# A change to a kernel

A Trainium2 kernel in raw Bass. Each change is traced through the code before it is run; then its result is given, and at the end why.

## The inputs

From the reference program:

~~~python
kernel_name = 'mk_gnn_resnorm_d2_gnn_r32_5a5948'
~~~

The reference program's inputs, by name, type and shape:

~~~text
x: float32 [3125, 32]
src: int32 [103125]
dst: int32 [103125]
edge_attr_16: float32 [103125, 16]
L0_gnn_Wf1: float32 [80, 64]
L0_gnn_bf1: float32 [64]
L0_gnn_Wf2: float32 [64, 64]
L0_gnn_bf2: float32 [64]
L0_gnn_Wn1: float32 [64, 64]
L0_gnn_bn1: float32 [64]
L0_gnn_Wn2: float32 [64, 32]
L0_gnn_bn2: float32 [32]
L1_gnn_W: float32 [64, 32]
L1_gnn_b: float32 [32]
~~~

## The kernel

This version passes the check below. Parts that the changes do not touch are left out, as marked.

~~~python
import concourse.bass as bass
from concourse import mybir
from contextlib import ExitStack
P = 128
N, F = 3125, 32
E, FE = 103125, 16
HID = 64
NB = 25
NP = NB * P
NPS = NP + P
PAD_NODE = N
TRASH = N + 1
CHUNKS = [(j, min(4, NB - j)) for j in range(0, NB, 4)]
G = 4
GS = 6
CS = G * GS
ES = CS * P
NS = -(-E // ES)
NG = NS * GS
EP = NS * ES
HW = HID + 1
SW = F + 1
# ... lines 23 to 30 stand in the diff
ELAST = E - (NS - 1) * ES
FULLE, RESTE = ELAST // CS, ELAST % CS
assert TRASH + P <= NPS and FULLX * NB == N and NS * CS % TC == 0
def build(nc, x, src, dst, ea, Wf1, bf1, Wf2, bf2, Wn1, bn1, Wn2, bn2, W, b, out):
    fp32, i32, u32 = mybir.dt.float32, mybir.dt.int32, mybir.dt.uint32
    u16, bf16 = mybir.dt.uint16, mybir.dt.bfloat16
    ALU, ACT, AX = mybir.AluOpType, mybir.ActivationFunctionType, mybir.AxisListType.X
    ds = bass.ds
    SRC, DST = 0, 1
    ctx = ExitStack()
    with ctx:
        def sb(name, shape, dt=fp32):
            return ctx.enter_context(nc.sbuf_tensor(name, shape, dt))
        def pb(name, shape):
            return ctx.enter_context(nc.psum_tensor(name, shape, fp32))
        def sem(name):
            return ctx.enter_context(nc.semaphore(name))
# ... lines 48 to 53 left out
        xparts = sb("xparts", [P, NB, XW], bf16)
# ... lines 55 to 62 left out
        tables = shared[:, 0:NB * 4 * HID].rearrange("p (j f) -> p j f", j=NB)
        parts = shared[:, 0:G * NB * HW].rearrange("p (t j f) -> p t j f", t=G, j=NB)
        hid_win_sum = sb("hid_win_sum", [HW, NP])
        nei_part_sum = shared[0:XW + 1, 0:NP]
        nei_win_sum = shared[0:SW, NP:2 * NP]
        Wends = sb("Wends", [F + 1, 4 * HID])
# ... lines 69 to 79 left out
        row_no = sb("row_no", [P, P])
        col_no = sb("col_no", [P, 1])
        trash = sb("trash", [P, 1])
        below = sb("below", [P, P])
        ident = sb("ident", [P, P])
        ones = sb("ones", [P, 1])
        zrow = sb("zrow", [P, (NB + 1) * HW])
        ends = [sb(f"ends{i}", [P, NS, CS], i32) for i in range(2)]
        base_in = sb("base_in", [P, NS], i32)
        base_i = sb("base_i", [P, NS], i32)
        base = sb("base", [P, NS])
# ... lines 91 to 97 stand in the diff
        ea_in = [sb(f"ea_in{r}", [P, G, FE]) for r in range(R)]
# ... lines 99 to 121 stand in the diff
        nT, uT, fT = two(spare[0], 2 * F + 1, 0), two(spare[0], HID + 1, 8 * P), two(spare[0], HID, 16 * P)
        xT, hT = two(spare[1], F + 1, 0), two(spare[1], HW, 8 * P)
        cat = zrow[:, 0:NB * 2 * F].rearrange("p (j f) -> p j f", j=NB)
        ps_pre = [pb(f"ps_pre{i}", [P, 512]) for i in range(2)]
        ps_dd = [[pb(f"ps_dd{i}_{j}", [P, 512]) for j in range(2)] for i in range(2)]
# ... lines 127 to 132 stand in the diff
        s_zero = sem("zeros_made")
        s_const = sem("constants_made")
        s_chain = sem("vector_chain")
        s_xT = sem("xT_made")
        s_xTc = sem("xT_copied")
        s_rows = sem("rows_made")
        s_rowsd = sem("rows_copied_by_dve")
        s_rowsa = sem("rows_copied_by_act")
# ... lines 141 to 144 left out
        s_xp = sem("x_parts_ready")
# ... lines 146 to 151 stand in the diff
        s_win_in = sem("win_rows_landed")
        s_bc = [sem(f"ends_bc_landed{i}") for i in range(2)]
# ... lines 154 to 156 left out
        s_prep = sem("prep_ready")
        s_T = sem("eaT_made")
        s_Tc = sem("eaT_copied")
# ... lines 160 to 165 stand in the diff
        s_one1 = sem("l1_one_hots_made")
        s_xg1 = sem("l1_features_gathered")
        s_xg1c = sem("l1_features_copied")
        s_hid = sem("hid_ready")
        s_B = sem("hid_used")
# ... lines 171 to 173 left out
        s_win_free = sem("ps_win_free")
# ... lines 175 to 184 left out
        s_link1 = sem("l1_prep_chain")
        s_prep1 = sem("l1_prep_ready")
        s_B1 = sem("l1_rows_used")
        s_sums1 = sem("l1_sums_ready")
        s_sums1_free = sem("l1_sums_free")
        s_put1 = [sem(f"l1_scattered{c}") for c in range(G)]
        s_win1_free = sem("l1_ps_win_free")
# ... lines 192 to 202 stand in the diff
        @block.sync
        def _(sp):
# ... lines 205 to 229 left out
            def program(windows):
# ... lines 231 to 245 left out
                def load_supertile(s):
# ... lines 247 to 250 left out
                    for side in range(2):
                        sp.dma_start(ends_bc[side][:, ds(s % 2, 1), :].rearrange("p a e -> p (a e)"),
                                     bc_rows(side, s)).then_inc(s_bc[side], 16)
# ... lines 254 to 260 stand in the diff
                load_supertile(0)
                with sp.Fori(0, NS - 1) as s:
# ... lines 263 to 269 left out
                sp.dma_start(x1_table.rearrange("(p j) f -> p j f", j=NB), x1[:, :, :]).then_inc(s_x1t, 16)
# ... lines 271 to 282 stand in the diff
                        sp.wait_ge(s_put1[t], 16 * (1 + NG))
                        sp.dma_start(parts[:, t, :, 0:SW], nei_sum[t][0:NP, :].rearrange("(p j) f -> p j f", j=NB)).then_inc(s_parts1, 16)
# ... lines 285 to 293 left out
        def _(pool):
# ... lines 295 to 305 left out
            def program(windows):
# ... lines 307 to 314 left out
                def gather(m, o):
                    pool.wait_ge(s_idx, m + 1)
                    pool.nop(nofuse=True)
                    for side in sides:
                        for c in range(G):
                            pool.indirect_dma_start(
                                out=got[side][:, o % depth, c, :], out_offset=None, in_=row_table[side],
                                in_offset=bass.IndirectOffsetOnAxis(ap=get_idx[side][o % depth][:, c:c + 1], axis=0))\
                                .then_inc(s_got[side][o % depth][c], 16)
                def scatter(n, g):
# ... lines 325 to 329 left out
                    for j, side in enumerate(sides):
                        for c in range(G):
# ... lines 332 to 334 left out
                            pool.indirect_dma_start(
                                out=hid_sum[c], in_=sums[side][:, g % 2, c, :], in_offset=None,
# ... lines 337 to 349 stand in the diff
                    for g in range(GS):
                        step(s, g, gather, scatter)
# ... lines 352 to 356 left out
                def gather1(m, o):
                    pool.wait_ge(s_idx1, m + 1)
                    pool.nop(nofuse=True)
                    for c in range(G):
                        pool.indirect_dma_start(
                            out=got1[:, o % depth, c, 0:F], out_offset=None, in_=x1_table,
                            in_offset=bass.IndirectOffsetOnAxis(ap=get_idx[SRC][o % depth][:, c:c + 1], axis=0))\
                            .then_inc(s_got1[o % depth][c], 16)
                def scatter1(n, g):
# ... lines 366 to 370 left out
                    for c in range(G):
                        pool.indirect_dma_start(
# ... lines 373 to 380 stand in the diff
                for g in range(GS):
                    step(NS - 1, g, gather1, None if windows else scatter1)
            with pool.If(fast == 1):
                program(True)
            with pool.Else():
# ... lines 386 to 398 stand in the diff
            for c in range(G):
# ... lines 400 to 404 left out
            act.dma_start(bn1s[:, :], bn1.rearrange("(n a) -> n a", a=1)).then_inc(s_w, 16)
            act.dma_start(Wn2b[0:HID, :], Wn2).then_inc(s_w, 16)
# ... lines 407 to 425 stand in the diff
                    nc.scalar.activation(ends_T[side][:, 4 * h:4 * h + 4, :],
                                         (ps_pre[0], ps_pre[1])[h][0:TC, :].rearrange("r (t p) -> r t p", t=4), ACT.Copy).then_inc(s_endsTc, 1)
            act.wait_ge(s_flag, 1)
            fast = act.value_load(flag[0:1, 0:1], min_val=0, max_val=1)
            def program(windows):
# ... lines 431 to 436 left out
                def relu(n, s, g):
# ... lines 438 to 440 left out
                    else:
                        act.wait_ge(s_pre, n + 1)
                        before = ps_pre[g % 2][:, :]
# ... lines 444 to 452 stand in the diff
                    for side in sides:
                        last = nc.scalar.activation(
                            sums[side][:, g % 2, :, :],
                            ps_dd[side][g % 2][:, 0:G * HW].rearrange("p (c f) -> p c f", c=G), ACT.Copy)
# ... lines 457 to 470 stand in the diff
                for g in range(GS):
                    step(NS - 1, g)
                for t in range(NC + 2):
# ... lines 474 to 478 left out
                    if 2 <= t:
                        q = t - 2
                        w = CHUNKS[q][1] * P
                        act.wait_ge(s_n[4], q + 1)
# ... lines 483 to 511 stand in the diff
                act.wait_ge(s_sq, 2)
                nc.scalar.activation(stat[:, 2, :], stat[:, 1, :], ACT.Sqrt, bias=eps[:, 0:1], scale=1.0 / F).then_inc(s_sqd, 1)
# ... lines 514 to 518 left out
        def _(dve):
# ... lines 520 to 525 left out
            v.memset(ends[DST][:, NS - 1, :], PAD_NODE)
            v.memset(ends[SRC][:, NS - 1, :], PAD_NODE)
            v.memset(xn[96:P, :, :], 0.0)
            v.memset(Cblk[:, :, :], 0.0)
            v.memset(zrow[:, :], 0.0).then_inc(s_zero, 1)
            v.memset(xT[F:F + 1, :, :], 1.0)
            v.memset(ones[:, :], 1.0)
            v.memset(eps[:, :], EPS)
            v.memset(xg[:, :, XW:XW + 1], 1.0)
# ... lines 535 to 550 left out
            for side in range(2):
                v.tensor_copy(ends_f[side][:, :], ends[side][:, :, :].rearrange("p s c -> p (s c)")).then_inc(s_endsf, 1)
# ... lines 553 to 558 stand in the diff
            flat = local[:, :, :].rearrange("p s c -> p (s c)")
# ... lines 560 to 581 left out
            def program(windows):
# ... lines 583 to 590 left out
                def col(side, s, g):
# ... lines 592 to 627 stand in the diff
                    dve.wait_ge(s_pre, n + 1)
# ... lines 629 to 634 left out
                    if not windows:
                        ins.then_inc(s_a, 1)
                        dve.wait_ge(s_a, n + 1)
# ... lines 638 to 661 stand in the diff
                        copy_idx(s, o, which, signal)
                    elif not (isinstance(s, int) and s == NS - 1):
# ... lines 664 to 672 stand in the diff
# ... lines 673 to 675 left out
# ... lines 676 to 691 stand in the diff
                link(v.tensor_tensor(parts[:, 2, :, :], parts[:, 2, :, :], parts[:, 3, :, :], ALU.add))
# ... lines 693 to 721 left out
                if windows:
# ... lines 723 to 747 stand in the diff
                        prep1(n + 1, s, g + 1)
# ... lines 749 to 756 stand in the diff
                win1_sums = [(nei_win_sum, ps_win, SW), (nei_part_sum, ps_dd[SRC][1], XW + 1)]
# ... lines 758 to 769 stand in the diff
                                      ps_pre[h][:, 0:nj * SW].rearrange("p (j f) -> p j f", j=nj)).then_inc(s_m[1], 1)
# ... lines 771 to 792 left out
# ... lines 793 to 799 stand in the diff
                for j in range(nj):
# ... lines 801 to 806 stand in the diff
                pe.wait_ge(s_xTc, q + 1)
# ... lines 808 to 830 left out
            def program(windows):
# ... lines 832 to 847 left out
                def pre(n, s, g):
# ... lines 849 to 859 left out
# ... lines 860 to 890 stand in the diff
# ... lines 891 to 893 left out
                    for side in sides:
                        for c in range(G):
                            h0 = HW * (1 - side)
# ... lines 897 to 909 stand in the diff
# ... lines 910 to 926 left out
                for t in range(NC + 3):
# ... lines 928 to 942 left out
                    if t >= 3:
# ... lines 944 to 947 left out
                        for j in range(CHUNKS[q][1]):
                            last = nc.tensor.matmul((ps_eaT, ps_win)[q % 2][:, j * F:(j + 1) * F], uT[:, q % 2, j * P:(j + 1) * P],
# ... lines 950 to 963 stand in the diff
                    o = mine.index(g)
                    for c in range(G):
                        pe.wait_ge(s_got1[o % depth][c], 16 * (s * (len(mine) // depth) + o // depth + 1))
                    for c in range(G):
                        if windows:
                            last = nc.tensor.matmul(ps_win[0:SW, 0:P], got1[:, o % depth, c, :], in_win[:, g % R, c, :],
                                                    start=o == 0 and c == 0, stop=g == mine[-1] and c == G - 1)
                        else:
                            last = nc.tensor.matmul(ps_dd[DST][g % 2][:, c * SW:(c + 1) * SW], same[DST][:, g % R, c, :],
                                                    got1[:, o % depth, c, :], start=True, stop=True)
                    last.then_inc(s_B1, 1)
# ... lines 975 to 986 stand in the diff
                    part_cols = nei_part_sum.rearrange("f (p j) -> f j p", j=NB)
# ... lines 988 to 1015 left out
_OUTS = [((N, F), 'float32')]
def kernel(**inputs):
# ... lines 1018 to 1023 left out
    for name in _INS:
        a = _np.ascontiguousarray(inputs[name])
        arrays[f"in_{name}_dram"] = a
        args.append(nc.dram_tensor(f"in_{name}_dram", a.shape, _mybir.dt.from_np(a.dtype), kind="ExternalInput").ap())
    for i, (shape, dtype) in enumerate(_OUTS):
        dt = _mybir.dt.from_np(_np.dtype(dtype))
        args.append(nc.dram_tensor(f"out_{i}_dram", shape, dt, kind="ExternalOutput").ap())
    build(nc, *args)
    r = _run(nc, [arrays], core_ids=[0])
    got = tuple(r.results[0][f"out_{i}_dram"] for i in range(len(_OUTS)))
    return got[0]
~~~

## The check

Each version is built for the chip and then run in the instruction-level simulator with its race detector on. The run must end, and the outputs must be finite and agree with the reference within bounds. A version can fail by a data race, a semaphore race, a deadlock, NaN or inf, wrong values, a read of memory that it has not written, or a refusal by the build. The simulator fills memory that was never written with NaN and refuses most reads of bytes that still belong to an earlier tile.

## Change 1, to the kernel above

~~~diff
--- before.py
+++ after.py
@@ -23,8 +23,10 @@
 R = 3
 PARTS = 3
 XW = PARTS * F
-BY_PE = (3, 5)
-HALF = 13
+BY_PE = (4, 5)
+WIDE = len(BY_PE) * G * P
+HOT = 12
+PIECES = {GS - 1: range(0, 7), 0: range(7, 13), 1: range(13, 19), 2: range(19, NB)}
 TC = 102
 EPS = 1e-5
 FULLX = N // NB
@@ -91,7 +93,10 @@
         base_p = sb("base_p", [P, NS])
         local = sb("local", [P, NS, CS])
         ends_f = [sb(f"ends_f{i}", [P, NS * CS]) for i in range(2)]
-        ends_T = [sb(f"ends_T{i}", [TC, NS * CS // TC, P], u16) for i in range(2)]
+        xs_room = sb("xs_room", [P, WIDE])
+        xs = xs_room[0:XW, :]
+        ends_T = [xs_room[0:TC, :].bitcast(u16)[:, i * EP // TC:(i + 1) * EP // TC].rearrange("r (t p) -> r t p", p=P)
+                  for i in range(2)]
         reach = sb("reach", [P, 4])
         flag = sb("flag", [1, 1], i32)
         ends_bc = [sb(f"ends_bc{i}", [P, 2, ES], u16) for i in range(2)]
@@ -99,23 +104,27 @@
         win_rows = sb("win_rows", [P, 2, 2 * HID])
         get_idx = [[sb(f"get_idx{i}_{r}", [P, G], u32) for r in range(4)] for i in range(2)]
         put_idx = [[sb(f"put_idx{i}_{r}", [P, G], u32) for r in range(GS)] for i in range(2)]
-        got = [sb("got_src", [P, 4, G, 2 * HID]), sb("got_dst", [P, R, G, 2 * HID])]
+        one_of = sb("one_of", [P, HOT, WIDE], bf16)
+        no_hots = one_of[:, :, :].rearrange("p j e -> p (j e)").bitcast(fp32)
+        def ring(at, depth, width):
+            return no_hots[:, at:at + depth * G * width].rearrange("p (r c f) -> p r c f", r=depth, c=G)
+        got = [sb("got_src", [P, 4, G, 2 * HID])[:, :, :, :], ring(0, R, 2 * HID)]
         got1 = sb("nei_rows", [P, 4, G, SW])
-        one_of = sb("one_of", [P, NB, G * P], bf16)
-        xs = sb("xs", [XW, G * P])
-        xg = sb("xg", [P, G, XW + 1], bf16)
-        in_win_b = sb("in_win_b", [P, 2, G, P], bf16)
-        same = [sb(f"same{i}", [P, R, G, P]) for i in range(2)]
+        xg = sb("xg", [P, WIDE // P, XW + 1], bf16)
+        in_win_b = sb("in_win_b", [P, len(BY_PE), G, P], bf16)
+        apart = [sb(f"apart{i}", [P, G, P]) for i in range(2)]
+        trash_shift = [sb(f"trash_shift{i}", [P, NS, CS]) for i in range(2)]
+        base_before = sb("base_before", [P, NS + 1], i32)
+        same = [sb("same_src", [P, R, G, P])[:, :, :, :], ring(R * G * 2 * HID, R, P)]
         earlier = sb("earlier", [P, G, P])
         dup = sb("dup", [P, G])
         shift = sb("shift", [P, G])
-        loc = sb("loc", [P, R, G])
         in_win = sb("in_win", [P, R, G, P])
         in_winT = sb("in_winT", [P, R, G, P])
         eaT = sb("eaT", [G * FE, 2, P])
         pre_sum = sb("pre_sum", [P, 2, G * 2 * HID])
         hid = sb("hid", [P, 2, G, 2 * HW])
-        sums = [sb(f"sums{i}", [P, 2, G, HW]) for i in range(2)]
+        sums = [sb("sums_src", [P, 2, G, HW])[:, :, :, :], ring(R * G * (2 * HID + P), 2, HW)]
         spare = [ends_bc[i][:, :, :].rearrange("p a e -> p (a e)").bitcast(fp32) for i in range(2)]
         def two(room, rows, at):
             return room[0:rows, at:at + 8 * P].rearrange("k (a n) -> k a n", a=2)
@@ -127,6 +136,7 @@
         ps_eaT = pb("ps_eaT", [P, 512])
         ps_win = pb("ps_win", [P, 512])
         s_w = sem("weights_in")
+        s_we = sem("first_weights_in")
         s_x = sem("x_in")
         s_ends = sem("ends_in")
         s_iota = sem("iotas_made")
@@ -146,6 +156,7 @@
         s_tab = sem("row_tables_written")
         s_far = sem("reach_counted")
         s_reach = sem("reach_made")
+        s_winz = sem("window_banks_zeroed")
         s_fold = sem("fold_zeroed")
         s_flag = sem("flag_made")
         s_ea = [sem(f"ea_landed{r}") for r in range(R)]
@@ -160,6 +171,10 @@
         s_pre = sem("pre_made")
         s_a = sem("add_chain")
         s_add = sem("pre_summed")
+        s_apart = sem("distances_made")
+        s_mask = sem("masks_made")
+        s_apart1 = sem("l1_distances_made")
+        s_mask1 = sem("l1_masks_made")
         s_one = sem("one_hots_made")
         s_xg = sem("features_gathered")
         s_xgc = sem("features_copied")
@@ -192,11 +207,11 @@
         s_parts1 = sem("l1_sums_in")
         s_m = [sem(f"l1_node_step{i}") for i in range(10)]
         s_out = sem("out_written")
-        W_DMAS = 4 + 4 + 2 * G + 2 + 1 + 1 + 2 + 2 + 2 * PARTS
+        W_DMAS = 2 * G + 2 + 1 + 1 + 2 + 2 + 2 * PARTS
         NC = len(CHUNKS)
         def plan(windows):
             mine = [g for g in range(GS) if not (windows and g in BY_PE)]
-            return mine, (4 if len(mine) == 4 else 3)
+            return mine, (4 if windows else 3)
         def bc_rows(side, s):
             return ends_list[side][ds(s * ES, ES)].rearrange("(a n) -> a n", a=1).to_broadcast([P, ES])
         block = ctx.enter_context(nc.Block())
@@ -254,7 +269,7 @@
                 def supertile(s, first=False):
                     for g in range(GS):
                         load_ea(s * GS + g, s, g)
-                        if g == R and not (isinstance(s, int) and s == NS - 1):
+                        if g == 1 and not (isinstance(s, int) and s == NS - 1):
                             sp.wait_ge(s_pre, s * GS + 1)
                             sp.wait_ge(s_prep, s * GS + 1)
                             load_supertile(s + 1)
@@ -271,12 +286,13 @@
                 again = SRC if windows else DST
                 sp.wait_ge(s_n[7], NC)
                 if windows:
-                    sp.wait_ge(s_one, len(BY_PE) * NS * NB)
+                    sp.wait_ge(s_one, NS * NB)
                 sp.dma_start(ends_bc[again][:, 0, :], bc_rows(again, 0)).then_inc(s_bc[again], 16)
                 with sp.Fori(1, NS) as s:
-                    sp.wait_ge(s_prep1, (s - 1) * GS + 2)
                     if windows:
-                        sp.wait_ge(s_one1, (s - 1) * len(BY_PE) * NB + 1)
+                        sp.wait_ge(s_one1, (s - 1) * NB + 1)
+                    else:
+                        sp.wait_ge(s_mask1, (s - 1) * GS + 1)
                     sp.dma_start(ends_bc[again][:, ds(s % 2, 1), :].rearrange("p a e -> p (a e)"), bc_rows(again, s)).then_inc(s_bc[again], 16)
                 if not windows:
                     for t in range(G):
@@ -337,13 +353,14 @@
                                 out_offset=bass.IndirectOffsetOnAxis(ap=put_idx[side][g][:, c:c + 1], axis=0),
                                 compute_op=ALU.add).then_inc(s_put[c], 16)
                 pool.sem_inc(s_sums_free, 1)
-                gather(0, 0)
-                gather(1, 1)
+                lead = depth - 1
+                for o in range(lead):
+                    gather(o, o)
                 def step(s, g, gather, scatter):
                     if g in mine:
                         o = mine.index(g)
-                        if not (isinstance(s, int) and o + 2 >= k_mine):
-                            gather(s * k_mine + o + 2, (o + 2) % k_mine)
+                        if not (isinstance(s, int) and o + lead >= k_mine):
+                            gather(s * k_mine + o + lead, (o + lead) % k_mine)
                     if scatter:
                         scatter(s * GS + g, g)
                 with pool.Fori(0, NS - 1) as s:
@@ -373,8 +390,8 @@
                             out=nei_sum[c], in_=sums[DST][:, g % 2, c, 0:SW], in_offset=None,
                             out_offset=bass.IndirectOffsetOnAxis(ap=put_idx[DST][g][:, c:c + 1], axis=0),
                             compute_op=ALU.add).then_inc(s_put1[c], 16)
-                gather1(0, 0)
-                gather1(1, 1)
+                for o in range(lead):
+                    gather1(o, o)
                 with pool.Fori(0, NS - 1) as s:
                     for g in range(GS):
                         step(s, g, gather1, None if windows else scatter1)
@@ -386,13 +403,26 @@
                 program(False)
         @block.scalar
         def _(act):
+            def copy_xT(q):
+                act.wait_ge(s_xT, q + 1)
+                w = CHUNKS[q][1] * P
+                nc.scalar.activation(xT[0:F, q % 2, 0:w], (ps_eaT, ps_win)[q % 2][0:F, 0:w], ACT.Copy).then_inc(s_xTc, 1)
+            both = Wf1[0:2 * F, :].rearrange("(k r) f -> r k f", k=2)
+            act.dma_start(Wends[0:F, 0:2 * HID].rearrange("r (k f) -> r k f", k=2), both).then_inc(s_we, 16)
+            for k in range(2):
+                act.dma_start(Wends[0:F, (2 + k) * HID:(3 + k) * HID], Wf1[F * (1 - k):F * (2 - k), :]).then_inc(s_we, 16)
             act.wait_ge(s_zero, 1)
-            for k in range(4):
-                r = F * (k in (1, 2))
-                act.dma_start(Wends[0:F, k * HID:(k + 1) * HID], Wf1[r:r + F, :]).then_inc(s_w, 16)
             for k in range(2):
-                act.dma_start(Wends[F:F + 1, k * HID:(k + 1) * HID], bf1.rearrange("(a n) -> a n", a=1)).then_inc(s_w, 16)
-                act.dma_start(Wends[F:F + 1, (2 + k) * HID:(3 + k) * HID], zrow[0:1, 0:HID]).then_inc(s_w, 16)
+                act.dma_start(Wends[F:F + 1, k * HID:(k + 1) * HID], bf1.rearrange("(a n) -> a n", a=1)).then_inc(s_we, 16)
+            copy_xT(0)
+            for q, (j0, nj) in enumerate(CHUNKS):
+                if q + 1 < NC:
+                    copy_xT(q + 1)
+                if nj > 2:
+                    act.wait_ge(s_rows, q + 1)
+                    nc.scalar.activation(tables[:, j0 + 2:j0 + nj, :],
+                                         (ps_pre[1], ps_dd[SRC][1])[q % 2][:, 0:(nj - 2) * 4 * HID]
+                                         .rearrange("p (j f) -> p j f", f=4 * HID), ACT.Copy).then_inc(s_rowsa, 1)
             for t in range(PARTS):
                 for k in range(2):
                     act.dma_start(Wsrc[t * F:(t + 1) * F, k * HID:(k + 1) * HID], Wf1[F * (1 - k):F * (2 - k), :]).then_inc(s_w, 16)
@@ -407,19 +437,6 @@
             act.dma_start(Wn2b[HID:HID + 1, :], bn2.rearrange("(a n) -> a n", a=1)).then_inc(s_w, 16)
             act.dma_start(Wb[0:2 * F, :], W).then_inc(s_w, 16)
             act.dma_start(Wb[2 * F:2 * F + 1, :], b.rearrange("(a n) -> a n", a=1)).then_inc(s_w, 16)
-            def copy_xT(q):
-                act.wait_ge(s_xT, q + 1)
-                w = CHUNKS[q][1] * P
-                nc.scalar.activation(xT[0:F, q % 2, 0:w], (ps_eaT, ps_win)[q % 2][0:F, 0:w], ACT.Copy).then_inc(s_xTc, 1)
-            copy_xT(0)
-            for q, (j0, nj) in enumerate(CHUNKS):
-                if q + 1 < NC:
-                    copy_xT(q + 1)
-                if nj > 2:
-                    act.wait_ge(s_rows, q + 1)
-                    nc.scalar.activation(tables[:, j0 + 2:j0 + nj, :],
-                                         (ps_pre[1], ps_dd[SRC][1])[q % 2][:, 0:(nj - 2) * 4 * HID]
-                                         .rearrange("p (j f) -> p j f", f=4 * HID), ACT.Copy).then_inc(s_rowsa, 1)
             for side in range(2):
                 for h in range(2):
                     act.wait_ge(s_endsT, 2 * side + h + 1)
@@ -444,9 +461,35 @@
                     nc.scalar.activation(
                         hid[:, g % 2, :, :].rearrange("p c (k f) -> p c k f", k=2)[:, :, :, 0:HID],
                         before.rearrange("p (c k f) -> p c k f", c=G, k=2), ACT.Relu).then_inc(s_hid, 1)
-                def copy_xs(s, g):
-                    act.wait_ge(s_xg, s * len(BY_PE) + BY_PE.index(g) + 1 + 1)
-                    nc.scalar.activation(xs[:, :], ps_dd[DST][0][0:XW, :], ACT.Copy).then_inc(s_xgc, 1)
+                def copy_xs(s):
+                    act.wait_ge(s_xg, HOT + (s + 1) * NB)
+                    for k in range(len(BY_PE)):
+                        nc.scalar.activation(xs[:, k * G * P:(k + 1) * G * P], ps_dd[DST][k][0:XW, :], ACT.Copy).then_inc(s_xgc, 1)
+                def col(side, s, g, c):
+                    return ends_f[side][:, :].rearrange("p (s c) -> p s c", s=NS)[:, ds(s, 1), g * G + c:g * G + c + 1].rearrange("p a c -> p (a c)")
+                def equal(jobs, n, distance, made):
+                    for k, (to, scalars, others) in enumerate(jobs):
+                        for c in range(G):
+                            last = nc.scalar.activation(apart[k][:, c, :], others(c), ACT.Abs, bias=scalars(c), scale=-1.0)
+                        last.then_inc(distance, 1)
+                    for k, (to, scalars, others) in enumerate(jobs):
+                        act.wait_ge(distance, n * len(jobs) + k + 1)
+                        last = nc.scalar.activation(to, apart[k][:, :, :], ACT.Relu, bias=ones[:, 0:1], scale=-1.0)
+                    last.then_inc(made, 1)
+                def job_same(side, s, g):
+                    return (same[side][:, g % R, :, :], lambda c: col(side, s, g, c),
+                            lambda c: ends_bc[side][:, ds(s % 2, 1), (g * G + c) * P:(g * G + c + 1) * P].rearrange("p a q -> p (a q)"))
+                def job_window(to, s, g):
+                    return (to, lambda c: local[:, ds(s, 1), g * G + c:g * G + c + 1].rearrange("p a c -> p (a c)"),
+                            lambda c: row_no[:, :])
+                def masks(n, s, g):
+                    act.wait_ge(s_B, n + 1)
+                    for side in sides:
+                        act.wait_ge(s_bc[side], 16 * (s + 1))
+                    jobs = [job_same(side, s, g) for side in sides]
+                    if windows:
+                        jobs.append(job_window(in_win[:, g % R, :, :], s, g))
+                    equal(jobs, n, s_apart, s_mask)
                 def copy_sums(n, g):
                     act.wait_ge(s_B, R + n + 1)
                     act.wait_ge(s_sums_free, n + 1)
@@ -457,14 +500,19 @@
                     last.then_inc(s_sums, 1)
                 copy_eaT(0, 0)
                 copy_eaT(1, 1)
+                masks(0, 0, 0)
+                masks(1, 0, 1)
                 def step(s, g):
                     n = s * GS + g
-                    if g + 1 < GS and g + 1 not in mine:
-                        copy_xs(s, g + 1)
+                    more = not (isinstance(s, int) and g + 2 >= GS)
+                    if windows and g == BY_PE[0] - 1:
+                        copy_xs(s)
                     relu(n, s, g)
-                    if not (isinstance(s, int) and g + 2 >= GS):
+                    if more:
                         copy_eaT(n + 2, (g + 2) % GS)
                     copy_sums(n, g)
+                    if more:
+                        masks(n + 2, s + (g + 2) // GS, (g + 2) % GS)
                 with act.Fori(0, NS - 1) as s:
                     for g in range(GS):
                         step(s, g)
@@ -483,29 +531,43 @@
                         nc.scalar.activation(uT[0:HID, q % 2, 0:w], ps_dd[1][q % 2][0:HID, 0:w], ACT.Relu, bias=bn1s[:, 0:1]).then_inc(s_n[5], 1)
                 act.wait_ge(s_sq, 1)
                 nc.scalar.activation(stat[:, 2, :], stat[:, 1, :], ACT.Sqrt, bias=eps[:, 0:1], scale=1.0 / F).then_inc(s_sqd, 1)
+                def masks1(n, s, g):
+                    act.wait_ge(s_B1, n + 1)
+                    if windows:
+                        to = in_win[:, g % R, :, :] if g in mine else in_win_b[:, BY_PE.index(g), :, :]
+                        equal([job_window(to, s, g)], n, s_apart1, s_mask1)
+                    else:
+                        act.wait_ge(s_bc[DST], 16 * (s + 1 + NS))
+                        equal([job_same(DST, s, g)], n, s_apart1, s_mask1)
+                def copy_sums1(n, g):
+                    act.wait_ge(s_B1, R + n + 1)
+                    act.wait_ge(s_sums1_free, n + 1)
+                    nc.scalar.activation(
+                        sums[DST][:, g % 2, :, 0:SW],
+                        ps_dd[DST][g % 2][:, 0:G * SW].rearrange("p (c f) -> p c f", c=G), ACT.Copy).then_inc(s_sums1, 1)
+                def copy_xg(s):
+                    act.wait_ge(s_xg1, HOT + (s + 1) * NB)
+                    act.wait_ge(s_B1, R + s * GS + 1)
+                    for k in range(len(BY_PE)):
+                        nc.scalar.activation(xg[:, k * G:(k + 1) * G, 0:XW],
+                                             ps_dd[DST][k][:, 0:G * XW].rearrange("p (c f) -> p c f", c=G), ACT.Copy).then_inc(s_xg1c, 1)
                 if not windows:
                     act.sem_inc(s_sums1, 2)
-                    def copy_sums1(n, g):
-                        act.wait_ge(s_B1, R + n + 1)
-                        act.wait_ge(s_sums1_free, n + 1)
-                        nc.scalar.activation(
-                            sums[DST][:, g % 2, :, 0:SW],
-                            ps_dd[DST][g % 2][:, 0:G * SW].rearrange("p (c f) -> p c f", c=G), ACT.Copy).then_inc(s_sums1, 1)
-                    with act.Fori(0, NS) as s:
-                        for g in range(GS):
-                            copy_sums1(s * GS + g, g)
-                if windows:
-                    def copy_xg(s, g):
-                        act.wait_ge(s_xg1, s * len(BY_PE) + BY_PE.index(g) + 1 + 1)
-                        if g == BY_PE[0]:
-                            act.wait_ge(s_B1, R + s * GS + 1)
-                        else:
-                            act.wait_ge(s_B1, R + s * GS + BY_PE[0] + 1)
-                        nc.scalar.activation(xg[:, :, 0:XW], ps_dd[DST][BY_PE.index(g)][:, 0:G * XW].rearrange("p (c f) -> p c f", c=G),
-                                             ACT.Copy).then_inc(s_xg1c, 1)
-                    with act.Fori(0, NS) as s:
-                        for g in BY_PE:
-                            copy_xg(s, g)
+                masks1(0, 0, 0)
+                masks1(1, 0, 1)
+                def step1(s, g):
+                    n = s * GS + g
+                    if windows and g == BY_PE[0] - 1:
+                        copy_xg(s)
+                    if not windows:
+                        copy_sums1(n, g)
+                    if not (isinstance(s, int) and g + 2 >= GS):
+                        masks1(n + 2, s + (g + 2) // GS, (g + 2) % GS)
+                with act.Fori(0, NS - 1) as s:
+                    for g in range(GS):
+                        step1(s, g)
+                for g in range(GS):
+                    step1(NS - 1, g)
                 for q, (j0, nj) in enumerate(CHUNKS):
                     act.wait_ge(s_m[3], q + 1)
                     nc.scalar.activation(nT[0:2 * F, q % 2, 0:nj * P], ps_pre[q % 2][0:2 * F, 0:nj * P], ACT.Copy).then_inc(s_m[4], 1)
@@ -553,6 +615,10 @@
             v.memset(hid_win_sum[:, :], 0.0)
             link(v.tensor_scalar(base[:, :], base_in[:, :], float(NP - P), None, ALU.min))
             v.tensor_copy(base_i[:, :], base[:, :])
+            v.memset(base_before[:, 0:1], 0)
+            v.tensor_copy(base_before[:, 1:NS + 1], base[:, :])
+            for side in range(2):
+                v.tensor_scalar(trash_shift[side][:, :, :], ends[side][:, :, :], -1.0, trash[:, 0:1], ALU.mult, ALU.add)
             v.tensor_scalar(base_p[:, :], base[:, :], col_no[:, 0:1], None, ALU.add)
             link(v.tensor_tensor(local[:, :, :], ends[DST][:, :, :],
                                  base[:, :].rearrange("p (s a) -> p s a", a=1).to_broadcast([P, NS, CS]), ALU.subtract))
@@ -592,36 +658,29 @@
                     return ends[side][:, ds(s, 1), g * G:(g + 1) * G].rearrange("p a c -> p (a c)")
                 def bcast(side, s, g):
                     return ends_bc[side][:, ds(s % 2, 1), g * G * P:(g + 1) * G * P].rearrange("p a (c q) -> p (a c) q", q=P)
-                def wide(small):
-                    return small.rearrange("p (c a) -> p c a", a=1).to_broadcast([P, G, P])
                 def rows(small):
                     return small.rearrange("p (a q) -> p a q", a=1).to_broadcast([P, G, P])
+                def cols(array, s, g):
+                    return array[:, ds(s, 1), g * G:(g + 1) * G].rearrange("p a c -> p (a c)")
                 def dedup(side, s, g, after):
-                    after(v.tensor_tensor(same[side][:, g % R, :, :], bcast(side, s, g), wide(col(side, s, g)), ALU.is_equal))
                     after(v.tensor_tensor(earlier[:, :, :], same[side][:, g % R, :, :], rows(below[:, :]), ALU.mult))
-                    v.tensor_scalar(shift[:, :], col(side, s, g), -1.0, trash[:, 0:1], ALU.mult, ALU.add)
                     after(v.tensor_reduce(out=dup[:, :], in_=earlier[:, :, :], axis=AX, op=ALU.max))
-                    after(v.tensor_tensor(shift[:, :], shift[:, :], dup[:, :], ALU.mult))
+                    after(v.tensor_tensor(shift[:, :], cols(trash_shift[side], s, g), dup[:, :], ALU.mult))
                     return v.tensor_tensor(put_idx[side][g][:, :], shift[:, :], col(side, s, g), ALU.add)
-                def in_window(s, g, after, to):
-                    after(v.tensor_scalar(loc[:, g % R, :], col(DST, s, g), base[:, ds(s, 1)], None, ALU.subtract))
-                    return v.tensor_tensor(to, rows(row_no[:, :]), wide(loc[:, g % R, :]), ALU.is_equal)
-                LINKS = 4 + 1 if windows else 2 * 4
+                LINKS = 3 * len(sides)
                 def prep(n, s, g):
                     count = [0]
                     def after(ins):
                         count[0] += 1
                         ins.then_inc(s_link, 1)
                         dve.wait_ge(s_link, n * LINKS + count[0])
-                    for side in range(2):
-                        dve.wait_ge(s_bc[side], 16 * (s + 1))
-                    dve.wait_ge(s_B, n + 1)
-                    last = dedup(SRC, s, g, after)
+                    dve.wait_ge(s_mask, n + 1)
+                    for side in sides:
+                        last = dedup(side, s, g, after)
                     if windows:
-                        in_window(s, g, after, in_win[:, g % R, :, :])
+                        dve.wait_ge(s_bc[DST], 16 * (s + 1))
+                        dve.wait_ge(s_B, n + 1)
                         last = v.tensor_scalar(in_winT[:, g % R, :, :], bcast(DST, s, g), base_p[:, ds(s, 1)], None, ALU.is_equal)
-                    else:
-                        last = dedup(DST, s, g, after)
                     last.then_inc(s_prep, 1)
                 def add(n, s, g):
                     o = mine.index(g)
@@ -638,24 +697,22 @@
                         ins = v.tensor_tensor(acc, acc, got[DST][:, o % depth, :, :].rearrange("p c f -> p (c f)"), ALU.add)
                     ins.then_inc(s_add, 1)
                 def flush(s, signal, sums_of, ready, need):
-                    first = dve.value_load(base_i[0:1, ds(s, 1)], min_val=0, max_val=NP - P)
+                    first = dve.value_load(base_before[0:1, ds(s, 1)], min_val=0, max_val=NP - P)
                     dve.wait_ge(ready, need)
                     for whole, bank, width in sums_of:
                         last = v.tensor_tensor(whole[0:width, ds(first, P)], whole[0:width, ds(first, P)], bank[0:width, 0:P], ALU.add)
                     last.then_inc(signal, 1)
-                def one_hots(s, g, half, used, made):
-                    turn = s * len(BY_PE) + BY_PE.index(g)
-                    if half == 0:
-                        dve.wait_ge(used, turn + 1)
-                    for j in range(half * HALF, NB if half else HALF):
-                        v.tensor_scalar(one_of[:, j, :],
-                                        ends_bc[SRC][:, ds(s % 2, 1), g * G * P:(g + 1) * G * P].rearrange("p a e -> p (a e)"),
+                def one_hots(s, piece, again, used, made):
+                    if piece[0] == 0:
+                        dve.wait_ge(s_bc[SRC], 16 * (s + 1 + again))
+                    for j in piece:
+                        dve.wait_ge(used, s * NB + j + 1)
+                        v.tensor_scalar(one_of[:, j % HOT, :],
+                                        ends_bc[SRC][:, ds(s % 2, 1), BY_PE[0] * G * P:BY_PE[0] * G * P + WIDE].rearrange("p a e -> p (a e)"),
                                         node_no[:, j:j + 1], None, ALU.is_equal).then_inc(made, 1)
-                def ahead(s, g, used, made):
-                    if windows:
-                        for half in range(2):
-                            if g + 3 - half in BY_PE:
-                                one_hots(s, g + 3 - half, half, used, made)
+                def ahead(s, g, again, used, made):
+                    if windows and g in PIECES and not (isinstance(s, int) and g == GS - 1):
+                        one_hots(s + 1 if g == GS - 1 else s, PIECES[g], again, used, made)
                 def next_idx(s, g, which, signal):
                     o = mine.index(g) + depth
                     if o < k_mine:
@@ -664,9 +721,10 @@
                         copy_idx(s + 1, o - k_mine, which, signal)
                 for o in range(depth):
                     copy_idx(0, o, sides, s_idx)
-                if windows:
-                    dve.sem_inc(s_win_free, 1)
                 prep(0, 0, 0)
+                if windows:
+                    v.memset(ps_win[:, :], 0.0).then_inc(s_winz, 1)
+                    one_hots(0, PIECES[GS - 1], 0, s_xg, s_one)
                 def step(s, g):
                     n = s * GS + g
                     if g + 1 < GS:
@@ -676,16 +734,18 @@
                     if g in mine:
                         add(n, s, g)
                         next_idx(s, g, sides, s_idx)
-                    ahead(s, g, s_xg, s_one)
+                    if windows and g == 0:
+                        flush(s, s_win_free, [(hid_win_sum, ps_win, HW)], s_B, R + s * GS)
+                    ahead(s, g, 0, s_xg, s_one)
+                if windows:
+                    dve.wait_ge(s_winz, 1)
                 with dve.Fori(0, NS - 1) as s:
                     for g in range(GS):
                         step(s, g)
-                    if windows:
-                        flush(s, s_win_free, [(hid_win_sum, ps_win, HW)], s_B, R + (s + 1) * GS)
                 for g in range(GS):
                     step(NS - 1, g)
                 if windows:
-                    flush(NS - 1, s_win_free, [(hid_win_sum, ps_win, HW)], s_B, R + NG)
+                    flush(NS, s_win_free, [(hid_win_sum, ps_win, HW)], s_B, R + NG)
                 v.memset(uT[HID:HID + 1, :, :], 1.0)
                 dve.wait_ge(s_parts, 16 * G)
                 link(v.tensor_tensor(parts[:, 0, :, :], parts[:, 0, :, :], parts[:, 1, :, :], ALU.add))
@@ -723,25 +783,23 @@
                     dve.wait_ge(s_x1, 1)
                     split(x1).then_inc(s_xp, 1)
                     v.memset(shared[0:XW + 1, 0:2 * NP], 0.0)
-                LINKS1 = 1 if windows else 4
                 def prep1(n, s, g):
                     count = [0]
                     def after(ins):
                         count[0] += 1
                         ins.then_inc(s_link1, 1)
-                        dve.wait_ge(s_link1, n * LINKS1 + count[0])
-                    dve.wait_ge(s_B1, n + 1)
-                    if windows:
-                        last = in_window(s, g, after, in_win[:, g % R, :, :] if g in mine else in_win_b[:, BY_PE.index(g), :, :])
-                    else:
-                        dve.wait_ge(s_bc[DST], 16 * (s + 1 + NS))
-                        last = dedup(DST, s, g, after)
-                    last.then_inc(s_prep1, 1)
-                if windows:
-                    dve.sem_inc(s_win1_free, 1)
+                        dve.wait_ge(s_link1, n * 3 + count[0])
+                    if not windows:
+                        dve.wait_ge(s_mask1, n + 1)
+                        dedup(DST, s, g, after).then_inc(s_prep1, 1)
                 for o in range(depth):
                     copy_idx(0, o, (SRC,), s_idx1)
                 prep1(0, 0, 0)
+                if windows:
+                    v.memset(ps_win[:, :], 0.0)
+                    v.memset(ps_dd[SRC][1][:, :], 0.0).then_inc(s_winz, 1)
+                    one_hots(0, PIECES[GS - 1], NS, s_xg1, s_one1)
+                    dve.wait_ge(s_winz, 2)
                 def step1(s, g):
                     n = s * GS + g
                     if g + 1 < GS:
@@ -749,8 +807,8 @@
                     elif not (isinstance(s, int) and s == NS - 1):
                         prep1(n + 1, s + 1, 0)
                     if windows and g == 0:
-                        dve.wait_ge(s_bc[SRC], 16 * (s + 1 + NS))
-                    ahead(s, g, s_xg1, s_one1)
+                        flush(s, s_win1_free, win1_sums, s_B1, R + s * GS)
+                    ahead(s, g, NS, s_xg1, s_one1)
                     if g in mine:
                         dve.wait_ge(s_B1, R + n + 1)
                         next_idx(s, g, (SRC,), s_idx1)
@@ -758,12 +816,10 @@
                 with dve.Fori(0, NS - 1) as s:
                     for g in range(GS):
                         step1(s, g)
-                    if windows:
-                        flush(s, s_win1_free, win1_sums, s_B1, R + (s + 1) * GS)
                 for g in range(GS):
                     step1(NS - 1, g)
                 if windows:
-                    flush(NS - 1, s_win1_free, win1_sums, s_B1, R + NG)
+                    flush(NS, s_win1_free, win1_sums, s_B1, R + NG)
                     for h, (j0, nj) in enumerate(((0, 15), (15, 10))):
                         dve.wait_ge(s_m[0], h + 1)
                         v.tensor_copy(total[:, j0:j0 + nj, :],
@@ -793,7 +849,6 @@
         @block.tensor
         def _(pe):
             pe.wait_ge(s_const, 1)
-            pe.wait_ge(s_w, 16 * W_DMAS)
             pe.wait_ge(s_x, 16)
             def x_T(q):
                 j0, nj = CHUNKS[q]
@@ -801,6 +856,7 @@
                     last = nc.tensor.transpose((ps_eaT, ps_win)[q % 2][0:F, j * P:(j + 1) * P], xn[:, j0 + j, :], ident[:, :])
                 last.then_inc(s_xT, 1)
             x_T(0)
+            pe.wait_ge(s_we, 16 * 5)
             for q, (j0, nj) in enumerate(CHUNKS):
                 if q + 1 < NC:
                     x_T(q + 1)
@@ -860,31 +916,30 @@
                     if by_pe:
                         pe.wait_ge(s_xgc, s * len(BY_PE) + BY_PE.index(g) + 1)
                         for c in range(G):
-                            last = nc.tensor.matmul(ps_pre[g % 2][:, c * 2 * HID:(c + 1) * 2 * HID], xs[:, c * P:(c + 1) * P],
+                            e0 = (BY_PE.index(g) * G + c) * P
+                            last = nc.tensor.matmul(ps_pre[g % 2][:, c * 2 * HID:(c + 1) * 2 * HID], xs[:, e0:e0 + P],
                                                     Wsrc[:, :], start=False, stop=c == G - 1)
                     last.then_inc(s_pre, 1)
-                def feature_gather(s, g, half, made, used, product):
-                    turn = s * len(BY_PE) + BY_PE.index(g)
-                    for j in range(half * HALF, NB if half else HALF):
-                        pe.wait_ge(made, turn * NB + j + 1)
-                        last = product(BY_PE.index(g), j)
-                    if half:
-                        last.then_inc(used, 1)
                 def ahead(s, g, made, used, product):
-                    if windows:
-                        for half in range(2):
-                            if g + 3 - half in BY_PE:
-                                feature_gather(s, g + 3 - half, half, made, used, product)
-                def columns(turn, j):
-                    return nc.tensor.matmul(ps_dd[DST][0][0:XW, :], xparts[:, j, :], one_of[:, j, :], start=j == 0, stop=j == NB - 1)
-                def rows(turn, j):
-                    for c in range(G):
-                        last = nc.tensor.matmul(ps_dd[DST][turn][:, c * XW:(c + 1) * XW], one_of[:, j, c * P:(c + 1) * P], xparts[:, j, :],
-                                                start=j == 0 and c == 0, stop=j == NB - 1 and c == G - 1)
+                    if windows and g in PIECES and not (isinstance(s, int) and s == NS - 1 and g == GS - 1):
+                        for j in PIECES[g]:
+                            pe.wait_ge(made, (s + 1 if g == GS - 1 else s) * NB + j + 1)
+                            product(j).then_inc(used, 1)
+                def columns(j):
+                    for k in range(len(BY_PE)):
+                        last = nc.tensor.matmul(ps_dd[DST][k][0:XW, :], xparts[:, j, :], one_of[:, j % HOT, k * G * P:(k + 1) * G * P],
+                                                start=j == 0, stop=j == NB - 1)
+                    return last
+                def rows(j):
+                    for k in range(len(BY_PE)):
+                        for c in range(G):
+                            e0 = (k * G + c) * P
+                            last = nc.tensor.matmul(ps_dd[DST][k][:, c * XW:(c + 1) * XW], one_of[:, j % HOT, e0:e0 + P], xparts[:, j, :],
+                                                    start=j == 0 and c == 0, stop=j == NB - 1 and c == G - 1)
                     return last
                 def use(n, s, g):
                     pe.wait_ge(s_hid, n + 1)
-                    pe.wait_ge(s_prep, n + 1)
+                    pe.wait_ge(s_mask, n + 1)
                     if windows:
                         if g == 0:
                             pe.wait_ge(s_win_free, s + 1)
@@ -897,13 +952,15 @@
                             last = nc.tensor.matmul(ps_dd[side][g % 2][:, c * HW:(c + 1) * HW], same[side][:, g % R, c, :],
                                                     hid[:, g % 2, c, h0:h0 + HW], start=True, stop=True)
                     last.then_inc(s_B, 1)
+                pe.wait_ge(s_w, 16 * W_DMAS)
                 if windows:
                     pe.wait_ge(s_xp, 1)
-                    pe.sem_inc(s_xg, 1)
-                    pe.sem_inc(s_xg1, 1)
+                    pe.sem_inc(s_xg, HOT)
+                    pe.sem_inc(s_xg1, HOT)
                 ea_T(0, 0, 0)
                 pre(0, 0, 0)
                 ea_T(1, 0, 1)
+                ahead(-1, GS - 1, s_one, s_xg, columns)
                 def step(s, g):
                     n = s * GS + g
                     end = isinstance(s, int) and s == NS - 1
@@ -950,14 +1007,14 @@
                                                     Wn2b[:, :], start=True, stop=True)
                         last.then_inc(s_n[6], 1)
                 def use1(n, s, g):
-                    pe.wait_ge(s_prep1, n + 1)
+                    pe.wait_ge(s_mask1, n + 1)
                     if windows and g == 0:
                         pe.wait_ge(s_win1_free, s + 1)
                     if g not in mine:
                         turn = BY_PE.index(g)
                         pe.wait_ge(s_xg1c, s * len(BY_PE) + turn + 1)
                         for c in range(G):
-                            last = nc.tensor.matmul(ps_dd[SRC][1][0:XW + 1, 0:P], xg[:, c, :], in_win_b[:, turn, c, :],
+                            last = nc.tensor.matmul(ps_dd[SRC][1][0:XW + 1, 0:P], xg[:, turn * G + c, :], in_win_b[:, turn, c, :],
                                                     start=turn == 0 and c == 0, stop=turn == len(BY_PE) - 1 and c == G - 1)
                         last.then_inc(s_B1, 1)
                         return
@@ -975,12 +1032,18 @@
                 if windows:
                     pe.wait_ge(s_xp, 2)
                 pe.wait_ge(s_n[7], NC)
-                with pe.Fori(0, NS) as s:
+                if windows:
+                    ahead(-1, GS - 1, s_one1, s_xg1, rows)
+                def step1(s, g):
+                    if not windows:
+                        pe.wait_ge(s_sums1, s * GS + g + 1)
+                    use1(s * GS + g, s, g)
+                    ahead(s, g, s_one1, s_xg1, rows)
+                with pe.Fori(0, NS - 1) as s:
                     for g in range(GS):
-                        if not windows:
-                            pe.wait_ge(s_sums1, s * GS + g + 1)
-                        use1(s * GS + g, s, g)
-                        ahead(s, g, s_one1, s_xg1, rows)
+                        step1(s, g)
+                for g in range(GS):
+                    step1(NS - 1, g)
                 if windows:
                     pe.wait_ge(s_win1_free, NS + 1)
                     win_cols = nei_win_sum.rearrange("f (p j) -> f j p", j=NB)
~~~

### Trace

1. Hunks in order.
- Constants: `BY_PE = (4, 5)`, `WIDE` 1024, `HOT` 12 and `PIECES` replace `HALF`.
- `ends_T` becomes a u16 view of the new `xs_room`, shared with `xs`.
- `one_of` becomes a 12-slot ring. `got[DST]`, `same[DST]` and `sums[DST]` are carved from it. New: `apart`, `trash_shift`, `base_before`.
- New semaphores: `s_we`, `s_winz`, `s_apart`, `s_mask`, `s_apart1`, `s_mask1`. `W_DMAS` loses 8, and depth is 4 in windows mode.
- SP: the next supertile loads at g == 1. Layer-1 broadcast waits change.
- Pool: `lead = depth - 1` gathers run ahead.
- ACT: first weights and table copies move to the front. `copy_xs` runs once per supertile. ACT builds `same` and `in_win` by Abs then Relu, signalling `s_mask`. Layer 1 is similar.
- DVE: `prep` waits on `s_mask`, then makes put indices and `in_winT`. `flush` moves to g == 0 of the next trip, with `ps_win` zeroed first. One-hots are made in pieces.
- PE: `ahead` uses pieces, `use` waits on `s_mask`, the weight wait is split, and layer 1's last trip is peeled.

2. Do the aliased sizes fit? ES = 24·128 = 3072, NS = 34, EP = 104448, and EP/TC = 1024 u16 per side. Two sides take 2048 u16 = 4096 bytes, exactly the 1024 fp32 of `xs_room`. `one_of` is 12·1024·2 = 24576 bytes = 6144 fp32. The rings take 1536 + 1536 + 520 = 3592, which fits. The `at` values 0, 1536 and 3072 do not overlap.

3. Can `xs` overwrite `ends_T` too early? `copy_xs` waits on `s_xg` at 12 + 25 = 37, so on all 25 one-hots of a supertile. The first waits on `s_bc[SRC]`, a broadcast read back from `ends_list`, which is filled out of `ends_T`. SP's wait between those transfers is in left-out lines; nothing printed contradicts the order.

4. Does the one-hot ring wrap safely? The slot is `j % HOT` while the wait is `s * NB + j + 1`. At s = 1, j = 0 the wait is 26, so 14 products are done; yet slot 0 last held j = 24 of s = 0, the 25th product. The count alone is not enough. DVE writes that piece in step g = 5, after `prep(n + 1, s + 1, 0)` has waited `s_mask` 7. ACT makes that mask after `s_B` 7; with 3 credits, `use` 0..3 are finished. PE issues `use(3)` in step 3, later than the g = 2 piece holding j = 24, and MATMULs complete in program order (the Trainium skill, TensorE page). For layer 1, `dve.wait_ge(s_B1, R + n + 1)` at g = 3 plays the same part. Within one supertile, j = 12 waits 13, so product 0 is done. The slots hold.

5. Does PE overwrite `ps_dd[DST]` before ACT copies it? The next `start=j == 0` comes in PE's g = 5 `ahead`. `pre` for groups 4 and 5 has already waited `s_xgc` at 2s + 1 and 2s + 2. Both banks are closed by those waits.

6. Are the mask values right? `Abs(local - row)` followed by `Relu(1 - d)` gives 1 at d = 0 and 0 for integer d ≥ 1. `bias=scalars(c)` is a [P,1] fp32 operand from `ends_f` or `local`, a legal form. Distances below 2^24 are exact.

7. Is the delayed flush counted correctly? At s = 0, `base_before[0]` is 0, `s_B` needs R and the bank was zeroed by `v.memset(ps_win[:, :], 0.0)`, so zero is added. At s the window is `base[s-1]`; the tail flush uses index NS, within NS + 1 columns. `s_win_free` reaches s + 1 at DVE's g = 0 step, meeting `use`.

8. Startup order in windows mode. What does each engine wait on first?
ACT: `copy_eaT(0, 0)`, `copy_eaT(1, 1)`, then `masks(0, 0, 0)`, `masks(1, 0, 1)`.
PE: `ea_T(0, 0, 0)`, `pre(0, 0, 0)`, `ea_T(1, 0, 1)`, then `ahead(-1, ...)`.
DVE: `copy_idx`, then `prep(0, 0, 0)`, which opens with `dve.wait_ge(s_mask, n + 1)`, that is `s_mask` ≥ 1.

9. What does `pre(0)` need? Its head is left out. The printed tail accumulates only source features (`xs` by `Wsrc`, `start=False`) for groups in `BY_PE`, and `relu` takes `ps_pre` directly in its else branch. The destination rows therefore have to reach `ps_pre` within `pre`, from `win_rows` through `in_winT`. SP fits this: it waits on `s_pre` before reloading the supertile buffers. The only printed writer of `in_winT` is `prep`, which ends in `last.then_inc(s_prep, 1)`. An ordered `pre(0)` therefore follows `prep(0)`.

10. Closing the chain: `prep(0)` needs `s_mask` ≥ 1, from `equal` in `masks(0, 0, 0)`. ACT gets there only after `copy_eaT(1, 1)`, which copies the transpose made by `ea_T(1, 0, 1)` and so has to await `s_T` for it. PE issues `ea_T(1)` only after `pre(0)`, which awaits `prep(0)`. The cycle is ACT → PE → DVE → ACT with no initial credit on `s_mask`.

11. Could a credit or other route break the cycle? `s_B` has R credits and lets `masks(0)` start, but ACT never reaches it. No line increments `s_mask` except `last.then_inc(made, 1)`. Before the change `prep` waited only on `s_bc`, `s_B` and its own `s_link` chain, so `pre(0)` could proceed without masks from ACT. In steady state, ACT makes mask n + 2 in step n, early enough; only the prologue is inverted.

12. Does the fallback share it? With `windows` false there is no `in_winT` in `prep`; destination rows come by `got[DST]` and `add`, so `pre` has no evident need of `prep`. The hang belongs to the fast path. The deciding flag comes from the data: 3072 edges at 33 per node span about 93 nodes if destinations are sorted, within the window of 128. Sorted inputs, for which the path is built, would take it.

13. Weighing: the ring and alias questions close; the prologue cycle does not. It would be met on every schedule of the fast path, before the first supertile finishes. What remains uncertain is the hidden head of `pre` and `copy_eaT`, and whether the inputs take the fast path. The forecast is a deadlock.

Verdict before the run: it deadlocks (chance of passing: 14 in 100).

### Result

The version read memory that it had not written, or went out of bounds.

~~~text
RuntimeError: Attempt to read data for sbuf tensor Wends (id: 17) accessed memory that's partially uninitialized
~~~

## Trying a fix

The message says that a read of `Wends` met bytes never written. `Wends` is `[F + 1, 4 * HID]`, 33 by 256. The five DMAs counted by `16 * 5` fill rows 0 to 31 and, from `bf1`, only columns 0 to 127 of row 32. The change deleted the copies from `zrow` into columns 128 to 255 of that row, which the table product likely reads whole. A memset before the `s_zero` increment restores the zeros: the `bf1` DMAs wait on `s_zero`, and PE waits on them, so no count changes. Separately, steps 8 to 10 show a startup cycle that this stop would hide: `masks(0, 0, 0)` stands behind `copy_eaT(1, 1)`. Its wait on `ea_T(1, 0, 1)`, and `pre(0, 0, 0)` waiting on `prep(0, 0, 0)`, are likely. The first masks are moved ahead.

~~~diff
--- before.py
+++ after.py
@@ -500,6 +500,6 @@
                     last.then_inc(s_sums, 1)
                 copy_eaT(0, 0)
+                masks(0, 0, 0)
                 copy_eaT(1, 1)
-                masks(0, 0, 0)
                 masks(1, 0, 1)
                 def step(s, g):
@@ -590,4 +590,5 @@
             v.memset(xn[96:P, :, :], 0.0)
             v.memset(Cblk[:, :, :], 0.0)
+            v.memset(Wends[F:F + 1, 2 * HID:4 * HID], 0.0)
             v.memset(zrow[:, :], 0.0).then_inc(s_zero, 1)
             v.memset(xT[F:F + 1, :, :], 1.0)
~~~

Every byte of row 32 of `Wends` is now written, and DVE, ACT, the DMA and `s_we` order the memset before the product. `masks(0, 0, 0)` now needs only the `s_B` credit and the first broadcasts, so `prep(0, 0, 0)` can release `pre(0, 0, 0)`. No count or space total moves. The remaining risk is a later fault in the one-hot ring, the aliases or layer 1, parts of which rest on left-out waits; a pass looks somewhat likelier than not. Chance of passing: 66 in 100.

The patched version failed with a data race.

~~~text
RaceCondition: Single-core race (core 0)
WRITE(apart0) without proper synchronization with prior op READ(apart0) which is Activation instruction #2784, but this WRITE is only synchronized with Activation instructions through #2783.
Prior Instruction I-3072 : ACT Activation wait:S[l1_distances_made]>=1 out=[dt.float32@in_win_set:[[1536, 128], [1, 512]]] in=[dt.float32@apart0_set:[[512, 128], [1, 512]], dt.float32@ones_set:[[1, 128], [1, 1]], -1, 0] func=ActivationFunctionType.Relu  update:S[l1_masks_made]++1
Current Instruction I-3074 : ACT Activation wait:S[l1_rows_used]>=2 out=[dt.float32@apart0_set:[[512, 128], [1, 128]]] in=[dt.float32@row_no_set:[[128, 128], [1, 128]], dt.float32@local_set+4:[[816, 128], [1, 1]], -1, 0] func=ActivationFunctionType.Abs 
~~~

### A second try, on top of the first

The run shows the first fault gone: the `Wends` read passed, layer 0's work ran, and a race that the early stop had hidden shows in layer 1. The prior instruction, I-3072, is the Relu of `masks1(0, 0, 0)`: it reads all of `apart0`, waits `l1_distances_made` at 1 and raises `l1_masks_made`. The current one, I-3074, is the first Abs of `masks1(1, 0, 1)`; it waits only `l1_rows_used` at 2, an initial credit, and overwrites `apart0`. It is synchronized through #2783, while the read is #2784. The change's `equal` orders each Relu behind its Abs but not the next call's Abs behind the last Relu. The semaphore `made` rises once per call, so call n has to wait for n. Inside `equal` that wait serves both layers and both modes.

~~~diff
--- before.py
+++ after.py
@@ -469,4 +469,5 @@
                     return ends_f[side][:, :].rearrange("p (s c) -> p s c", s=NS)[:, ds(s, 1), g * G + c:g * G + c + 1].rearrange("p a c -> p (a c)")
                 def equal(jobs, n, distance, made):
+                    act.wait_ge(made, n)
                     for k, (to, scalars, others) in enumerate(jobs):
                         for c in range(G):
~~~

`s_mask` and `s_mask1` each hold n increments once call n - 1 has finished, and its last Relu comes after every other read of `apart`, so both tiles are free. The increments come from earlier ACT instructions, so no cycle arises; at n = 0 the wait passes at once. Later increments are ordered behind the wait. Slot reuse in `in_win`, `xg` and the one-hot ring traces cleanly, yet layer 1's steady state is unrun and may hide another race. Chance of passing: 70 in 100.

The patched version passed the check.

The pass confirms the zeros and the wait on `made` together; no run tested moving `masks(0, 0, 0)` alone, which rests on left-out waits, nor was the patched version run on a chip. Both shown faults are cured. The wait also stands in layer 0, where no race was shown. Forecast 1's "needs only the `s_B` credit and the first broadcasts" is false: `copy_eaT(0, 0)` still stands before it.

## Why change 1 failed

The first rule is the stated check: a version fails by a read of memory that it has not written. Before the change, two copies of zeros supplied the missing half row. A chip would be harmed: `xT[F:F + 1, :, :]` is 1.0, so a matmul over that row adds whatever SBUF held to half of every table row. The lines of that product are left out, and this was not run on a chip.

The second rule is the race detector's: a compute instruction's write over a scratch tile must be ordered after the last read of it, by a wait that counts that read or something ordered after it, or by an explicit drain, even when both instructions are on one engine. Before the change `loc[:, g % R, :]` gave neighbouring groups separate slots, and `s_B1` guarded their reuse. `apart` has one slot per job, and the credits of `s_B1` say nothing about it. Harm from this overlap on a chip is not shown.

The trace in hindsight. Step 1 noted that `W_DMAS` loses 8 and that the first weights move, but not that five DMAs replace the eight. One covers two of the old copies; the two from `zrow[0:1, 0:HID]` have no successor. No later step visited `Wends`.

Step 6 checked the values of Abs and Relu, but no step asked when `apart` may be written again. Inside the steps of layer 0 the waits of `relu` and `copy_eaT` likely stand between two masks. In the change both prologues have two mask calls back to back; the first try put `copy_eaT(1, 1)` between those of layer 0, and those of layer 1 stayed.

Step 13 forecast an end in the prologue cycle, though the table build precedes it. The cycle of steps 8 to 11 remains likely, not shown: no run reached that prologue in the old order. The patched version does not have it, since `masks(0, 0, 0)` stands before `copy_eaT(1, 1)`.

To carry over. When a change regroups the DMAs that fill one tensor, lay the regions the new ones write against its full shape, and treat a removed copy of zeros as a write that needs a successor. A semaphore total that matches the new DMA count does not show the tensor is covered. For each new scratch tile, name the wait or explicit drain that puts its next write after its last read, directly or through something ordered after that read, at every caller.
